# Phase-2 schedule rework: earlier projection of token batches, four output slots for the expert blocks, and a new order of work on the GpSimd queue

A Trainium2 kernel in raw Bass, reviewed for correctness before it was run.

## The reference

~~~python
import numpy as np
import jax
import jax.numpy as jnp
def _softmax(x, axis=-1):
    return jax.nn.softmax(x, axis=axis)
def _gelu(x):
    return jax.nn.gelu(x, approximate=True)
def _silu(x):
    return jax.nn.silu(x)
def _sigmoid(x):
    return jax.nn.sigmoid(x)
def _layernorm(x, axis=-1, eps=1e-05):
    m = jnp.mean(x, axis=axis, keepdims=True)
    v = jnp.var(x, axis=axis, keepdims=True)
    return (x - m) / jnp.sqrt(v + eps)
def _scatter_add(tgt, idx, src, axis=0):
    return tgt.at[idx].add(src)
def _segment_sum(src, seg, n):
    return jax.ops.segment_sum(src, seg, n)
kernel_name = 'mk_metaformer_d1_conv_nchw384_r2_8828d5'
def setup_inputs(seed: int=0):
    np.random.seed(seed)
    _w = jnp.asarray
    def _rec_inputs():
        import jax
        import jax.numpy as jnp
        _gk = jax.random.key(seed)
        x = -0.0002221 + 1 * jax.random.normal(jax.random.fold_in(_gk, 1), (1, 192, 128, 128), jnp.float32)
        return x
    x = _rec_inputs()
    def _L0_conv_setup():
        import jax, jax.numpy as jnp
        import numpy as np
        from jax import lax
        EPS_LN = 1e-05
        EPS_NORM = 1e-12
        NUM_HEADS = 8
        key = jax.random.key(seed)
        ks = jax.random.split(key, 5)
        b, c, h, w = (1, 192, 128, 128)
        return {'x': jax.random.normal(ks[0], (b, c, h, w), dtype=jnp.float32), 'spatial_interaction': jax.random.uniform(ks[1], (b, 1, h, w), dtype=jnp.float32), 'ln_w': jnp.ones((c,), dtype=jnp.float32), 'ln_b': jnp.zeros((c,), dtype=jnp.float32), 'w_qkv': jax.random.normal(ks[2], (3 * c, c), dtype=jnp.float32) * (1.0 / np.sqrt(c)), 'w_dw': jax.random.normal(ks[3], (3 * c, 1, 3, 3), dtype=jnp.float32) * (1.0 / 3.0), 'w_proj': jax.random.normal(ks[4], (c, c), dtype=jnp.float32) * (1.0 / np.sqrt(c)), 'temperature': jnp.ones((NUM_HEADS, 1, 1), dtype=jnp.float32)}
    _L0_conv_all = _L0_conv_setup()
    _L0_conv_in = {k: v for k, v in _L0_conv_all.items() if k in ('spatial_interaction', 'ln_w', 'ln_b', 'w_qkv', 'w_dw', 'w_proj', 'temperature')}
    del _L0_conv_all
    def _L0_ffn_setup():
        import jax, jax.numpy as jnp
        import numpy as np
        NUM_EXPERTS = 4
        TOP_K = 2
        DIM = 192
        HID = 4 * DIM
        key = jax.random.key(seed)
        ks = jax.random.split(key, 5)
        B, S = (16, 1024)
        scale_in = 1.0 / np.sqrt(DIM)
        scale_hid = 1.0 / np.sqrt(HID)
        return {'x': jax.random.normal(ks[0], (B, S, DIM), dtype=jnp.float32), 'gate_w': jax.random.normal(ks[1], (DIM, NUM_EXPERTS), dtype=jnp.float32) * scale_in, 'gate_b': jnp.zeros((NUM_EXPERTS,), dtype=jnp.float32), 'w1': jax.random.normal(ks[2], (NUM_EXPERTS, DIM, HID), dtype=jnp.float32) * scale_in, 'b1': jnp.zeros((NUM_EXPERTS, HID), dtype=jnp.float32), 'w2': jax.random.normal(ks[3], (NUM_EXPERTS, HID, DIM), dtype=jnp.float32) * scale_hid, 'b2': jnp.zeros((NUM_EXPERTS, DIM), dtype=jnp.float32)}
    _L0_ffn_all = _L0_ffn_setup()
    _L0_ffn_in = {k: v for k, v in _L0_ffn_all.items() if k in ('gate_w', 'gate_b', 'w1', 'b1', 'w2', 'b2')}
    del _L0_ffn_all
    return {'x': x, 'L0_conv_spatial_interaction': _L0_conv_in['spatial_interaction'], 'L0_conv_ln_w': _L0_conv_in['ln_w'], 'L0_conv_ln_b': _L0_conv_in['ln_b'], 'L0_conv_w_qkv': _L0_conv_in['w_qkv'], 'L0_conv_w_dw': _L0_conv_in['w_dw'], 'L0_conv_w_proj': _L0_conv_in['w_proj'], 'L0_conv_temperature': _L0_conv_in['temperature'], 'L0_ffn_gate_w': _L0_ffn_in['gate_w'], 'L0_ffn_gate_b': _L0_ffn_in['gate_b'], 'L0_ffn_w1': _L0_ffn_in['w1'], 'L0_ffn_b1': _L0_ffn_in['b1'], 'L0_ffn_w2': _L0_ffn_in['w2'], 'L0_ffn_b2': _L0_ffn_in['b2']}
def reference(x, L0_conv_spatial_interaction, L0_conv_ln_w, L0_conv_ln_b, L0_conv_w_qkv, L0_conv_w_dw, L0_conv_w_proj, L0_conv_temperature, L0_ffn_gate_w, L0_ffn_gate_b, L0_ffn_w1, L0_ffn_b1, L0_ffn_w2, L0_ffn_b2):
    import jax
    import jax.numpy as jnp
    def _L0_conv_ref(x, spatial_interaction, ln_w, ln_b, w_qkv, w_dw, w_proj, temperature):
        import jax, jax.numpy as jnp
        import numpy as np
        from jax import lax
        EPS_LN = 1e-05
        EPS_NORM = 1e-12
        NUM_HEADS = 8
        b, c, h, w = x.shape
        heads = NUM_HEADS
        mu = jnp.mean(x, axis=1, keepdims=True)
        var = jnp.mean((x - mu) ** 2, axis=1, keepdims=True)
        xn = (x - mu) / jnp.sqrt(var + EPS_LN) * ln_w[None, :, None, None] + ln_b[None, :, None, None]
        qkv = jnp.einsum('bchw,oc->bohw', xn, w_qkv)
        qkv = lax.conv_general_dilated(qkv, w_dw, window_strides=(1, 1), padding='SAME', dimension_numbers=('NCHW', 'OIHW', 'NCHW'), feature_group_count=3 * c)
        q, k, v = jnp.split(qkv, 3, axis=1)
        q = q * spatial_interaction
        k = k * spatial_interaction
        v = v * spatial_interaction
        def split_heads(t):
            return t.reshape(b, heads, c // heads, h * w)
        q, k, v = (split_heads(q), split_heads(k), split_heads(v))
        q = q / jnp.maximum(jnp.linalg.norm(q, axis=-1, keepdims=True), EPS_NORM)
        k = k / jnp.maximum(jnp.linalg.norm(k, axis=-1, keepdims=True), EPS_NORM)
        attn = jnp.einsum('bhcn,bhdn->bhcd', q, k) * temperature[None]
        attn = jax.nn.softmax(attn, axis=-1)
        out = jnp.einsum('bhcd,bhdn->bhcn', attn, v)
        out = out.reshape(b, c, h, w)
        out = jnp.einsum('bchw,oc->bohw', out, w_proj)
        return out
    def _L0_ffn_ref(x, gate_w, gate_b, w1, b1, w2, b2):
        import jax, jax.numpy as jnp
        import numpy as np
        NUM_EXPERTS = 4
        TOP_K = 2
        DIM = 192
        HID = 4 * DIM
        scores = jnp.einsum('bsd,de->bse', x, gate_w) + gate_b
        probs = jax.nn.softmax(scores, axis=-1)
        topk_vals, topk_idx = jax.lax.top_k(probs, TOP_K)
        mask = jnp.sum(jax.nn.one_hot(topk_idx, NUM_EXPERTS, dtype=probs.dtype), axis=-2)
        masked = probs * mask
        masked = masked / (jnp.sum(masked, axis=-1, keepdims=True) + 1e-09)
        h = jax.nn.gelu(jnp.einsum('bsd,edh->ebsh', x, w1) + b1[:, None, None, :], approximate=False)
        y = jnp.einsum('ebsh,ehd->ebsd', h, w2) + b2[:, None, None, :]
        out = jnp.einsum('bse,ebsd->bsd', masked, y)
        return out
    def _gn(v, G=32, eps=1e-05):
        B_, C_, H_, W_ = v.shape
        g = v.reshape(B_, G, C_ // G, H_, W_)
        m = jnp.mean(g, axis=(2, 3, 4), keepdims=True)
        s = jnp.var(g, axis=(2, 3, 4), keepdims=True)
        return ((g - m) / jnp.sqrt(s + eps)).reshape(v.shape)
    def _ln_c(v, eps=1e-06):
        m = jnp.mean(v, axis=1, keepdims=True)
        s = jnp.var(v, axis=1, keepdims=True)
        return (v - m) / jnp.sqrt(s + eps)
    def _ln_t(v, eps=1e-05):
        m = jnp.mean(v, axis=-1, keepdims=True)
        s = jnp.var(v, axis=-1, keepdims=True)
        return (v - m) / jnp.sqrt(s + eps)
    def _to_tokens(v):
        B_, C_, H_, W_ = v.shape
        return v.reshape(B_, C_, H_ * W_).transpose(0, 2, 1)
    def _from_tokens(t, like):
        B_, C_, H_, W_ = like.shape
        return t.transpose(0, 2, 1).reshape(B_, C_, H_, W_)
    x = x + _L0_conv_ref(_ln_c(x), L0_conv_spatial_interaction, L0_conv_ln_w, L0_conv_ln_b, L0_conv_w_qkv, L0_conv_w_dw, L0_conv_w_proj, L0_conv_temperature)
    t = _to_tokens(x)
    t = t + _L0_ffn_ref(_ln_t(t), L0_ffn_gate_w, L0_ffn_gate_b, L0_ffn_w1, L0_ffn_b1, L0_ffn_w2, L0_ffn_b2)
    x = _from_tokens(t, x)
    return x
_drawn_inputs = setup_inputs
def setup_inputs(seed=0):
    import zlib
    import numpy as np
    out = dict(_drawn_inputs(seed))
    spreads = {'L0_conv_ln_w': (1.0, 0.2),
     'L0_conv_ln_b': (0.0, 0.296),
     'L0_conv_temperature': (1.0, 0.6),
     'L0_ffn_gate_b': (0.0, 0.1),
     'L0_ffn_b1': (0.0, 0.1),
     'L0_ffn_b2': (0.0, 0.1)}
    factors = {}
    for name, (base, spread) in spreads.items():
        noise = np.random.default_rng([zlib.crc32(name.encode()), seed]).standard_normal(out[name].shape)
        drawn = base * np.exp(spread * noise) if base else spread * noise
        out[name] = jnp.asarray(drawn.astype(out[name].dtype))
    for name, factor in factors.items():
        out[name] = (out[name] * factor).astype(out[name].dtype)
    return out
~~~

## The kernel before

This version passed the check below.

Parts that the change does not touch are left out, as marked.

~~~python
import concourse.bass as bass
from concourse import mybir
from contextlib import ExitStack
FP32 = mybir.dt.float32
F32R = mybir.dt.float32r
ALU = mybir.AluOpType
ACT = mybir.ActivationFunctionType
AX = mybir.AxisListType.X
C = 192
H = W = 128
ROWS = 4
TOK = ROWS * W
NB = H // ROWS
CA = 128
CB = C - CA
G2 = C // 2
HEADS = 8
HD = C // HEADS
E = 4
HID = 4 * C
CH = HID // 128
NCH = E * CH
LAG = 2
ZT = [(0, 128), (128, 128), (256, 128), (384, G2), (480, G2)]
QK = 3
KX = 3
CV, RV = 12, 8
GV = C // 2 // CV
KV, MV = CV * (RV + 2), CV * RV
PE_TAPS = [[0, 1, 2], [0, 1], [0, 1]]
DVE_TAPS = [[3, 4, 5, 6, 7], [2, 3, 4, 5, 6, 7], [2, 3, 4, 5, 6, 7]]
POOL_TAP = 8
HEAD_START = 3
CX = C + E
CY = CX + E
C3 = 3 * C + E
ZM = [128, 128, 128, C // 2, C // 2 + E]
CID, CG = 2 * CA, 2 * CA + 1
CW = CG + E
PIECE = 3 * 128
W1C = 4 * 128
BATCH = 4
NT = BATCH * ROWS
BIG = float(1 << 20)
EPS_C, EPS_LN, EPS_NORM, EPS_GATE = 1e-6, 1e-5, 1e-12, 1e-9
NEG = -1e30
class Step:
# ... lines 48 to 65 left out
    def within(self, lo, hi):
        return not self.static or lo <= self.val <= hi
def wait(eng, sem, value):
    if isinstance(value, int) and value <= 0:
        return
    eng.wait_ge(sem, value)
def steps(eng, emit, first, last, lo, hi, setup=None):
    assert (hi - lo) % 2 == 1
    for n in range(first, lo):
# ... lines 75 to 82 left out
def build(nc, x, spat, ln_w, ln_b, w_qkv, w_dw, w_proj, temperature, gate_w, gate_b, w1, b1, w2, b2, out):
    top = ExitStack()
    with top:
        def sb(stack, name, shape, dt=FP32):
            return stack.enter_context(nc.sbuf_tensor(name, shape, dt))
        def sem(name):
            return top.enter_context(nc.semaphore(name))
        u_dram = nc.dram_tensor("u_scratch", (E, H * W), FP32, kind="Internal").ap()
        xtok_dram = nc.dram_tensor("xtok_scratch", (H, W, C), FP32, kind="Internal").ap()
        v_dram = nc.dram_tensor("v_scratch", (2, H + 2, G2, W), FP32, kind="Internal").ap()
        v_view = v_dram.rearrange("g r p w -> p g r w")
        vc_dram = nc.dram_tensor("vc_scratch", (2, H, G2, W), FP32, kind="Internal").ap()
        w1s_dram = nc.dram_tensor("w1s_scratch", (E, 128, CH, W1C), FP32, kind="Internal").ap()
# ... lines 96 to 109 left out
        banks = [top.enter_context(nc.psum_tensor(f"bank{n}", [128, 512], FP32)) for n in range(8)]
# ... lines 111 to 122 left out
        with p1:
# ... lines 124 to 189 left out
            FIRST, LAST, LO, HI = -2, NB + 2, 5, NB - 6
# ... lines 191 to 201 left out
            PIECES_AT = {1: (0, 4), 2: (4, 8), NB - 5: (8, 12), NB - 4: (12, 16), NB - 2: (16, 20), NB: (20, 24)}
            LOAD_AT = {0: 0, 3: 1, NB - 3: 2, NB - 1: 3}
            FIRST_PIECE = (0, N_W1 // 2, N_W1, N_W1 + 4)
# ... lines 205 to 211 left out
            N_LD_Q, N_LD_W = 7, 13
            @blk.sync
            def _(sp):
# ... lines 215 to 262 left out
                def store_piece(n):
# ... lines 264 to 266 left out
                    for buf, o in ((wph, 0), (wpl, 128)):
                        sp.dma_start(w1s_dram[e, :, 3 * h:3 * h + 3, at + o:at + o + 128],
                                     buf[:, n % 4, :].bitcast(FP32).rearrange("p (m n) -> p m n", m=3)).then_inc(st_w[n % 4], 16)
                def step(i):
# ... lines 271 to 290 left out
                    for n, g in pieces_of(i - 1):
                        if n < N_W1:
                            store_piece(n)
                    if i.static and i.val in LOAD_AT:
                        load_experts(LOAD_AT[i.val])
                steps(sp, step, FIRST, LAST, LO, HI)
# ... lines 297 to 303 left out
            def _(pool):
# ... lines 305 to 328 left out
                def step(i):
# ... lines 330 to 344 left out
                    if b.within(0, NB - 1):
# ... lines 346 to 360 left out
                        pool.wait_ge(r_ok, 2 * b.val + 2)
                    if i.static and i.val == NB:
                        for ct in range(QK):
                            pool.wait_ge(dw_l[ct], n_dve[ct] * (NB - 1))
# ... lines 365 to 373 left out
            def _(act):
# ... lines 375 to 381 left out
                def copy_z(i, ct):
# ... lines 383 to 385 left out
                    if ct < QK:
                        wait(act, dw_l[ct], n_dve[ct] * (i.val - 1))
                        wait(act, dw_t, QK * (i.val - 2) + ct + 1)
                        nc.scalar.activation(zwin[i.par][:, ct, 2:6, 1:W + 1],
                                             zb[(i.par + ct) % 2][:, :].rearrange("p (r w) -> p r w", w=W),
                                             ACT.Identity, bias=bz[:, ct:ct + 1]).then_inc(z_a, 1)
                    else:
                        if ct == QK:
                            wait(act, st_v, 48 * i.val)
                        nc.scalar.activation(zv[0:m, ct - QK, :], zb[(i.par + ct) % 2][0:m, :], ACT.Identity,
                                             bias=bz[0:m, ct:ct + 1]).then_inc(z_a, 1)
                def act_tap(n, ct):
                    lo, hi = slots(n)
                    ky, kx = divmod(POOL_TAP, KX)
                    if n.static and n.val == NB:
                        act.wait_ge(row_z, 1)
                    wait(act, qs_ok, QK * (n.val - 1) + ct + 1)
                    nc.scalar.activation(last_tap[:, ct, lo:hi, :], zwin[n.par][:, ct, ky + lo:ky + hi, kx:kx + W], ACT.Identity,
                                         scale=wdw[:, ct, POOL_TAP:POOL_TAP + 1]).then_inc(lt_a, 1)
                def step(i):
# ... lines 406 to 427 left out
                    if (i - 1).within(0, NB):
                        act.wait_ge(z_a, 5 * min(i.val, NB) if i.static else 5 * i.val)
                        act_tap(i - 1, 0)
                    if n.within(0, NB):
# ... lines 432 to 483 left out
            def _(dve):
                def window_ready(n):
                    if n.within(0, NB - 1):
                        dve.wait_ge(z_a, 5 * n.val + QK)
                    wait(dve, carry, n.val)
                    if n.static and n.val == NB:
                        dve.wait_ge(row_z, 1)
                def tap(n, ct, k):
# ... lines 492 to 494 left out
                    if k == 0:
                        wait(dve, qs_ok, QK * (n.val - 1) + ct + 1)
                        dve.wait_ge(dw_t, QK * n.val + ct + 1)
                        before = db[(n.par + ct) % 2][:, lo * W:hi * W].rearrange("p (r w) -> p r w", w=W)
                    else:
                        dve.wait_ge(dw_l[ct], n_dve[ct] * n.val + k)
                        before = a
# ... lines 502 to 580 left out
            def _(pe):
                pe.wait_ge(const, 9)
                def dw(n, ct):
                    lo, hi = slots(n)
                    if ct == 0:
                        if n.within(0, NB - 1):
                            pe.wait_ge(z_a, 5 * n.val + QK)
                        wait(pe, carry, n.val)
                        if n.static and n.val == NB:
                            pe.wait_ge(row_z, 1)
                    if ct == 2 or not (n.static and n.val == 0):
                        last_n, last_ct = (n, 0) if ct == 2 else (n - 1, ct + 1)
                        pe.wait_ge(dw_l[last_ct], n_dve[last_ct] * last_n.val + 1)
                    for k, tap in enumerate(PE_TAPS[ct]):
# ... lines 595 to 611 left out
                def gram(n, t):
                    lo, hi = slots(n)
                    if lo <= t < hi:
                        c = tile_no(n, t)
                        pe.wait_ge(q_a, c + 1)
                        first = n.static and n.val == 0 and t == lo
                        final = n.static and n.val == NB
                        for g in (0, 1):
                            last = nc.tensor.matmul(gb[0:G2, g * G2:g * G2 + G2], qk_tok[:, t % 2, G2 * g:G2 * g + G2],
                                                    qk_tok[:, t % 2, C + G2 * g:C + G2 * g + G2],
                                                    start=(first and g == 0), stop=final, skip_group_check=True)
                        last.then_inc(gr_t, 1)
                def z(i, ct):
# ... lines 625 to 634 left out
                def step(i):
# ... lines 636 to 639 left out
                    if has_i:
                        pe.wait_ge(tn_dup, i.val + 1)
                        wait(pe, xt_a, 2 * min(i.val + 2, NB) if i.static else 2 * i.val + 4)
                        for h in (0, 1):
                            for t in range(ROWS):
# ... lines 645 to 651 left out
                    if b.within(0, NB - 1):
                        pe.wait_ge(ld_x[b.par], 48 * b.half + 48)
                        if i.static:
                            wait(pe, lo_ok, 2 * i.val + 2)
                            wait(pe, xt_a, 2 * b.val)
                        else:
                            pe.wait_ge(lo_ok, 2 * i.val + 2)
                        for t in range(ROWS):
# ... lines 660 to 711 left out
        with pv:
# ... lines 713 to 726 left out
            UNITS, PER = 8 * GV, 4
# ... lines 728 to 732 left out
            BS_L = 4
# ... lines 734 to 768 left out
            def _(pool):
# ... lines 770 to 777 left out
                def build(q):
                    h, g = divmod(q, GV)
                    wait(pool, bl_ok, q - 1)
                    for ky in range(3):
                        out = bsum[:, q % 2, :, :] if ky == 0 else bterm[:, :, :]
                        if ky:
                            pool.wait_ge(bs_l, BS_L * q + 2 * ky - 1 if ky == 1 else BS_L * q + 3)
                        ins = nc.gpsimd.tensor_tensor(out, band[:, ky, None, :].to_broadcast([KV, 3, MV]),
                                                      wcol[:, h, g, 3 * ky:3 * ky + 3, None].to_broadcast([KV, 3, MV]), ALU.mult)
                        ins.then_inc(bs_l, 1)
                        if ky:
                            pool.wait_ge(bs_l, BS_L * q + 2 * ky)
                            last = nc.gpsimd.tensor_tensor(bsum[:, q % 2, :, :], bsum[:, q % 2, :, :], bterm[:, :, :], ALU.add)
                            last.then_inc(bs_l if ky == 1 else bs_ok, 1)
                build(0)
                pool.wait_ge(at_v, 1)
# ... lines 794 to 834 left out
            def _(dve):
# ... lines 836 to 870 left out
                for u in range(UNITS):
                    if u and u % PER == 0:
                        band_lo(u // PER)
                    z_rest(u)
# ... lines 875 to 904 left out
        NG = NB // BATCH
        LIST = H * W + TOK
        DUMMY = E * LIST
        N_ROWS = DUMMY + 3 * TOK
        DUMP = H * W
        QUOTA = [2 * BATCH * (g + 1) - (E - 1) for g in range(NG - 1)] + [2 * NB + E - 1]
        NBLK = [q - p for q, p in zip(QUOTA, [0] + QUOTA)]
        B0 = [sum(NBLK[:g]) for g in range(NG)]
        NJ = QUOTA[-1]
        group_of_block = [g for g in range(NG) for _ in range(NBLK[g])]
        MAXB = max(max(NBLK), NB)
        LN_D, NORM_D, GATE_D, POS_D = 1, 2, 3, 4
        n_a = 2 * BATCH + POS_D
        n_beats = n_a + NJ + 2
        block_at = [None] * n_beats
        proj_at, gate_at = [None] * n_beats, [None] * n_beats
        for J in range(NJ):
            block_at[n_a + J] = J
        for s in range(NB):
            b, i = divmod(s, BATCH)
            proj_at[s if b < 2 else n_a + i if b == 2 else n_a + B0[b] - 16 + 2 * i] = s
        for n, s in enumerate(proj_at):
            if s is not None and s % BATCH == BATCH - 1:
                gate_at[n + GATE_D] = s // BATCH
        assert sorted(s for s in proj_at if s is not None) == list(range(NB))
        def at(table, n):
            return table[n] if 0 <= n < n_beats else None
        p2 = ExitStack()
        with p2:
            xs_dram = nc.dram_tensor("xs_scratch", (N_ROWS, CW), FP32, kind="Internal").ap()
            acc_dram = nc.dram_tensor("acc_scratch", (H * W + TOK, C), FP32, kind="Internal").ap()
            w1b = sb(p2, "w1b", [128, 2, CH, W1C], F32R)
            vd = sb(p2, "vd", [128, 2, 2, ROWS, W])
            xtok2 = sb(p2, "xtok2", [128, 2, ROWS, CX])
            x1 = sb(p2, "x1", [128, 3, ROWS, CX])
            XN = 2 * BATCH
# ... lines 941 to 973 left out
            stop = sb(p2, "stop", [128, E])
            tge = sb(p2, "tge", [128, 2, MAXB, E])
            tdl = sb(p2, "tdl", [128, E])
            tv = sb(p2, "tv", [128, 3, MAXB])
            b2b = sb(p2, "b2b", [128, E, C])
            b2w = sb(p2, "b2w", [128, 2, ROWS, C])
            wt = sb(p2, "wt", [128, 4, ROWS])
            tix = sb(p2, "tix", [128, 4, ROWS], mybir.dt.uint32)
            xs = sb(p2, "xs", [128, 2, ROWS, CW])
            xh_a = sb(p2, "p2xh_a", [CA, 2, TOK], F32R)
            xl_a = sb(p2, "p2xl_a", [CA, 2, TOK], F32R)
            x_c = sb(p2, "p2x_c", [128, 2, TOK], F32R)
            hf = sb(p2, "hf", [128, 3, TOK])
            hh = sb(p2, "hh", [128, 3, TOK], F32R)
            hl = sb(p2, "hl", [128, 3, TOK], F32R)
            yo = sb(p2, "yo", [128, 2, ROWS, C])
            FD = 4
            fin = xn[:, :, :, :].rearrange("p s t c -> p (s t c)")[:, 0:FD * ROWS * C].rearrange("p (s t c) -> p s t c", s=FD, t=ROWS)
            fin_a = x1[:, :, :, :].rearrange("p s t c -> p (s t c)")[:, 0:FD * TOK].rearrange("p (s n) -> p s n", s=FD)
            fin_b = vd[0:CB, :, :, :, :].rearrange("p a g r w -> p (a g r w)").rearrange("p (s n) -> p s n", s=FD)
            lb = banks[0:2]
            yb = banks[2:6]
            mb = banks[6:8]
            c2, ld_g = sem("c2"), sem("ld_g")
            ld_v = [sem("ld_v0"), sem("ld_v1")]
            ld_xt = [sem("ld_xt0"), sem("ld_xt1")]
            co_t, x1_ok, bn_l, st_l, rs_v, rs_l, tn2, tn2_id, sr_ok = (sem(s) for s in ("co_t", "x1_ok", "bn_l", "st_l", "rs_v", "rs_l", "tn2", "tn2_id", "sr_ok"))
            ex_in, ex_ok = sem("ex_in"), sem("ex_ok")
            u_ok, ri_ok = sem("u_ok"), sem("ri_ok")
            st_x1 = [sem(f"st_x1{p}") for p in range(3)]
            rt_v, msk_ok, pf_t, pf_ok, idx_ok, gate_ok, tb_ok, st_pad = (sem(s) for s in ("rt_v", "msk_ok", "pf_t", "pf_ok", "idx_ok", "gate_ok", "tb_ok", "st_pad"))
            st_sc = [sem(f"st_sc{p}") for p in range(XN)]
            PER_STEP = 2 * ROWS * 16
            ld_w1 = [[sem(f"ld_w1{p}{h}") for h in (0, 1)] for p in (0, 1)]
            ld_xs = [sem("ld_xs0"), sem("ld_xs1")]
            ac2, hi2, lo2 = sem("ac2"), sem("hi2"), sem("lo2")
            l1, gelu, hh_ok, hl_ok, y_t, y_v = (sem(s) for s in ("l1", "gelu", "hh_ok", "hl_ok", "y_t", "y_v"))
            meta_ok, b2_ok, ya_ok = sem("meta_ok"), sem("b2_ok"), sem("ya_ok")
            st_y = [sem("st_y0"), sem("st_y1")]
            PER_BLOCK = ROWS * 16
            ld_f = [sem(f"ld_f{p}") for p in range(FD)]
            st_a = [sem(f"st_a{p}") for p in range(FD)]
            st_b = [sem(f"st_b{p}") for p in range(FD)]
            ot_t, oa_ok, ob_ok = (sem(s) for s in ("ot_t", "oa_ok", "ob_ok"))
            Y_INC = CH - 1 + ROWS
            N_C2 = 16
            N_PAD = 4
            def second_done(J, k, t=ROWS - 1):
                return Y_INC * J + (k + 1 if k < CH - 1 else CH + t)
            def chunk_free(eng, J, k):
                if k >= 3:
                    eng.wait_ge(y_t, second_done(J, k - 3))
                elif J:
                    eng.wait_ge(y_t, second_done(J - 1, k - 3 + CH))
            def scattered(eng, upto):
                for p in range(XN):
                    wait(eng, st_sc[p], PER_STEP * ((upto + XN - p) // XN))
            def added(eng, J):
                eng.wait_ge(st_y[J % 2], PER_BLOCK * (J // 2 + 1))
            blk = p2.enter_context(nc.Block())
            @blk.sync
            def _(sp):
                exp_of = {}
                def load_prep(s):
                    if s >= 2:
                        sp.wait_ge(co_t, 2 * (s - 1))
                    for g in (0, 1):
                        sp.dma_start(vd[0:G2, s % 2, g, :, :], vc_view[:, g, s * ROWS:s * ROWS + ROWS, :]).then_inc(ld_v[s % 2], 16)
                    sp.dma_start(vd[G2:G2 + E, s % 2, 1, :, :].rearrange("e r w -> e (r w)"), u_dram[:, s * TOK:s * TOK + TOK]).then_inc(ld_v[s % 2], 16)
                    if s >= 2:
                        sp.wait_ge(x1_ok, ROWS * (s - 1))
                    sp.dma_start(xtok2[:, s % 2, :, 0:C], xtok_dram[s * ROWS:s * ROWS + ROWS].rearrange("r p c -> p r c")).then_inc(ld_xt[s % 2], 16)
                def store_x1(s):
                    sp.wait_ge(x1_ok, ROWS * s + ROWS)
                    sp.dma_start(acc_dram[s * TOK:s * TOK + TOK, :].rearrange("(r p) c -> p r c", p=128), x1[:, s % 3, :, 0:C]).then_inc(st_x1[s % 3], 16)
                def load_w1(J, h):
                    if h == 0:
                        g, j = group_of_block[J], J - B0[group_of_block[J]]
                        sp.wait_ge(tb_ok, g + 1)
                        exp_of[J] = sp.value_load(tab[0:1, g, 1, j:j + 1], min_val=0, max_val=E - 1)
# ... lines 1054 to 1062 left out
                def load_xs(J):
                    g = group_of_block[J]
                    j = J - B0[g]
                    sp.wait_ge(tb_ok, g + 1)
                    row = sp.value_load(tab[0:1, g, 0, j:j + 1], min_val=0, max_val=N_ROWS - TOK)
# ... lines 1068 to 1085 left out
                for n in range(n_beats):
                    J = block_at[n]
                    if J is not None and J + 1 < NJ:
                        load_w1(J + 1, 1)
                    for s in (at(proj_at, n + 1),):
                        if s is not None:
                            load_prep(s)
                    s = at(proj_at, n - 1)
                    if s is not None:
                        store_x1(s)
                    if J is not None and J + 2 < NJ:
                        load_w1(J + 2, 0)
                        load_xs(J + 2)
                    if at(gate_at, n - 1) == NG - 1:
                        fill_pads()
                    if n == 2:
                        sp.wait_ge(c2, N_C2)
                        for i in range(3):
                            r = DUMMY + i * TOK
                            sp.dma_start(xs_dram[r:r + TOK, :].rearrange("(p t) c -> p t c", t=ROWS), zrow[:, :, :]).then_inc(st_pad, 16)
                        sp.dma_start(acc_dram[DUMP:DUMP + TOK, :].rearrange("(p t) c -> p t c", t=ROWS), zrow[:, :, 0:C]).then_inc(st_pad, 16)
                    if n == n_a - 1:
                        load_w1(0, 0)
                        load_xs(0)
                        load_w1(0, 1)
                        load_w1(1, 0)
                        load_xs(1)
                added(sp, NJ - 2)
                added(sp, NJ - 1)
                for s in range(NB + FD - 1):
                    if s < NB:
                        load_fin(s)
                    if s >= FD - 1:
                        store_b(s - FD + 1)
                for p in range(FD):
                    sp.wait_ge(st_a[p], 16 * NB // FD)
                    sp.wait_ge(st_b[p], 16 * NB // FD)
            @blk.gpsimd
            def _(pool):
                nc.gpsimd.memset(zrow[:, :, :], 0.0).then_inc(c2, 1)
                nc.gpsimd.memset(tri[:, :, :, :], 1.0).then_inc(c2, 1)
                nc.gpsimd.memset(tri_s[:, :], 1.0).then_inc(c2, 1)
                nc.gpsimd.memset(scan[:, :, :, :], 0.0).then_inc(c2, 1)
                nc.gpsimd.memset(nbv[:, :], 0.0).then_inc(c2, 1)
# ... lines 1130 to 1147 left out
                nc.gpsimd.tensor_scalar(start[:, :], j1[:, 0:E + 1], float(LIST), 0.0, ALU.mult, ALU.add).then_inc(c2, 1)
                def scatter(b, part, parts):
                    pool.wait_ge(tn2_id, BATCH * (b + 1))
                    pool.wait_ge(gate_ok, b + 1)
                    pool.wait_ge(idx_ok, b + 1)
                    for t in range(part * NT // parts, (part + 1) * NT // parts):
                        s = b * BATCH + t // ROWS
                        src = xn[:, s % XN, t % ROWS, :]
                        for h in (0, 1):
                            nc.gpsimd.indirect_dma_start(xs_dram, bass.IndirectOffsetOnAxis(ap=idx[:, h, b * NT + t:b * NT + t + 1], axis=0),
                                                         src, None).then_inc(st_sc[s % XN], 16)
                def add_block(J):
                    pool.wait_ge(meta_ok, J + 1)
                    if J == B0[group_of_block[J]]:
                        for p in range(3):
                            pool.wait_ge(st_x1[p], 16 * ((BATCH * (group_of_block[J] + 1) + 2 - p) // 3))
                        if J == B0[NG - 1]:
                            pool.wait_ge(st_pad, 16 * (N_PAD + E))
                    if J:
                        added(pool, J - 1)
                    for t in range(ROWS):
                        pool.wait_ge(y_v, ROWS * J + t + 1)
                        nc.gpsimd.indirect_dma_start(acc_dram, bass.IndirectOffsetOnAxis(ap=tix[:, J % 4, t:t + 1], axis=0),
                                                     yo[:, J % 2, t, :], None, compute_op=ALU.add).then_inc(st_y[J % 2], 16)
                def inverse_std(s):
                    pool.wait_ge(st_l, s + 1)
                    nc.gpsimd.tensor_tensor(rstd2[:, s % 2, 0, :], mv2[:, s % 2, :, 1], pw[:, 2, :], ALU.add).then_inc(rs_v, 1)
                    pool.wait_ge(rs_v, s + 1)
                    nc.gpsimd.tensor_tensor(rstd2[:, s % 2, 1, :], rstd2[:, s % 2, 0, :], pw[:, 0, :], ALU.pow).then_inc(rs_l, 1)
                for n in range(n_beats):
                    for part in (1, 2, 3):
                        b = at(gate_at, n - 1 - part)
                        if b is not None:
                            scatter(b, part, 4)
                    s = at(proj_at, n - LN_D)
                    if s is not None:
                        inverse_std(s)
                    b = at(gate_at, n - 1)
                    if b is not None:
                        scatter(b, 0, 4)
                    J = at(block_at, n - 1)
                    if J is not None:
                        add_block(J)
            @blk.scalar
            def _(act):
                exp_of = {}
                def chunk(J, k):
                    c = CH * J + k
                    if k == 0:
                        g = group_of_block[J]
                        act.wait_ge(tb_ok, g + 1)
                        exp_of[J] = act.value_load(tab[0:1, g, 1, J - B0[g]:J - B0[g] + 1], min_val=0, max_val=E - 1)
                    act.wait_ge(l1, c + 1)
                    wait(act, hl_ok, c - 2)
                    nc.scalar.activation(hf[:, k % 3, :], lb[k % 2][:, :], ACT.Gelu, bias=b1_col[:, bass.ds(exp_of[J] * CH + k, 1)]).then_inc(gelu, 1)
                    act.wait_ge(gelu, c + 1)
                    chunk_free(act, J, k)
                    nc.scalar.activation(hh[:, k % 3, :], hf[:, k % 3, :], ACT.Copy).then_inc(hh_ok, 1)
                def bias(J, t):
                    act.wait_ge(meta_ok, J + 1)
                    if J >= 2:
                        act.wait_ge(y_v, ROWS * (J - 2) + t + 1)
                    nc.scalar.activation(b2w[:, J % 2, t, :], b2b[:, bass.ds(exp_of[J], 1), :].rearrange("p a c -> p (a c)"), ACT.Copy,
                                         scale=wt[:, J % 4, t:t + 1]).then_inc(b2_ok, 1)
                act.wait_ge(ld_g, 32)
                act.wait_ge(c2, N_C2)
                for n in range(n_beats):
                    J = block_at[n]
                    for k in range(CH):
                        if J is not None:
                            chunk(J, k)
                            if 1 <= k <= ROWS:
                                bias(J, k - 1)
                        if k == 1 and gate_at[n] is not None:
                            act.wait_ge(ex_in, gate_at[n] + 1)
                            nc.scalar.activation(rt[:, 2, :, :], rt[:, 1, :, :], ACT.Exp).then_inc(ex_ok, 1)
                        nxt = at(block_at, n + 1)
                        if k == 2 and nxt is not None:
                            act.wait_ge(ac2, 2 * nxt + 1)
                            wait(act, l1, CH * (nxt - 1))
                            nc.scalar.activation(xh_a[:, nxt % 2, :], mb[0][:, :], ACT.Copy).then_inc(hi2, 1)
                            act.wait_ge(ac2, 2 * nxt + 2)
                            nc.scalar.activation(x_c[:, nxt % 2, :], mb[1][:, :], ACT.Copy).then_inc(hi2, 1)
                        s = at(proj_at, n - NORM_D)
                        if k == 5 and s is not None:
                            act.wait_ge(tn2, s + 1)
                            nc.scalar.activation(xn[:, s % XN, :, C:CID], xn[:, s % XN, :, CA:C], ACT.Copy)
# ... lines 1235 to 1242 left out
            def _(dve):
# ... lines 1244 to 1341 left out
                def place(b):
# ... lines 1343 to 1350 left out
                    if b == 0:
                        link(nc.vector.memset(scan[:, 0, SC0, :], 0.0))
                    else:
                        link(nc.vector.tensor_copy(scan[:, 0, SC0, :], scan[:, 1, SC0 + NT, :]))
                    yield
# ... lines 1356 to 1436 left out
                    yield
                    dve.wait_ge(tb_ok, g + 1)
                    link(nc.vector.tensor_copy(start[:, 0:E], stop[:, :]))
                    yield
                def meta(J):
                    g = group_of_block[J]
                    dve.wait_ge(tb_ok, g + 1)
                    e = dve.value_load(tab[0:1, g, 1, J - B0[g]:J - B0[g] + 1], min_val=0, max_val=E - 1)
                    dve.wait_ge(ld_xs[J % 2], 16 * (J // 2 + 1))
                    if J >= 4:
                        added(dve, J - 4)
                        dve.wait_ge(b2_ok, ROWS * (J - 3))
                    nc.vector.tensor_copy(wt[:, J % 4, :], xs[:, J % 2, :, bass.ds(e + CG, 1)].rearrange("p t a -> p (t a)"))
                    nc.vector.tensor_copy(tix[:, J % 4, :], xs[:, J % 2, :, CID]).then_inc(meta_ok, 1)
                def expert_out(J):
                    if J >= 2:
                        added(dve, J - 2)
                    def upper(t):
                        dve.wait_ge(y_t, second_done(J, CH - 1, t))
                        dve.wait_ge(b2_ok, ROWS * J + t + 1)
                        nc.vector.scalar_tensor_tensor(out=yo[:, J % 2, t, :], in0=yb[t][:, 0:C], scalar=wt[:, J % 4, t:t + 1],
                                                       in1=b2w[:, J % 2, t, :], op0=ALU.mult, op1=ALU.add).then_inc(ya_ok, 1)
                    def lower(t):
                        dve.wait_ge(ya_ok, ROWS * J + t + 1)
                        nc.vector.scalar_tensor_tensor(out=yo[:, J % 2, t, :], in0=yb[t][:, C:2 * C], scalar=wt[:, J % 4, t:t + 1],
                                                       in1=yo[:, J % 2, t, :], op0=ALU.mult, op1=ALU.add).then_inc(y_v, 1)
                    upper(0)
                    for t in range(1, ROWS):
                        upper(t)
                        lower(t - 1)
                    lower(ROWS - 1)
                def some(work, n):
                    for _ in range(n):
                        next(work, None)
                nc.vector.reciprocal(rinv[:, :], rs_all[:, :]).then_inc(ri_ok, 1)
                dve.wait_ge(ri_ok, 1)
                for n in range(n_beats):
                    J, prev, nxt = block_at[n], at(block_at, n - 1), at(block_at, n + 1)
                    s = at(proj_at, n - LN_D)
                    old = at(proj_at, n - NORM_D)
                    gate_b, pos_b = at(gate_at, n + 1), at(gate_at, n - 1)
                    if gate_b is not None:
                        gate_next = gate(gate_b)
                    places = place(pos_b) if pos_b is not None else iter(())
                    for k in range(CH):
                        if k == 0:
                            if s is not None:
                                if pos_b is not None:
                                    dve.wait_ge(pf_t, pos_b + 1)
                                add_tokens(s)
                            some(places, 1)
                        if k == 1 and prev is not None:
                            expert_out(prev)
                        if k == 3 and nxt is not None:
                            if J is None:
                                some(places, 99)
                            dve.wait_ge(hi2, 2 * nxt + 2)
                            nc.vector.tensor_tensor(xl_a[:, nxt % 2, :], mb[0][:, :], xh_a[:, nxt % 2, :].bitcast(FP32), ALU.subtract).then_inc(lo2, 1)
# ... lines 1495 to 1497 left out
                        if J is not None:
                            c = CH * J + k
                            dve.wait_ge(hh_ok, c + 1)
                            chunk_free(dve, J, k)
                            nc.vector.tensor_tensor(hl[:, k % 3, :], hf[:, k % 3, :], hh[:, k % 3, :].bitcast(FP32), ALU.subtract).then_inc(hl_ok, 1)
                        if s is not None:
                            if k == 3:
                                moments_1(s)
                            if k == 4:
                                moments_2(s)
                        if k == 2 and old is not None:
                            normalise(old)
                        if k == 5 and gate_b is not None:
                            some(gate_next, 3)
                        if gate_at[n] is not None:
                            some(gate_next, (0, 0, 0, 5, 3, 99)[k])
                        some(places, (0, 2, 4, 5, 6, 99)[k])
                for s in range(NB):
                    dve.wait_ge(ot_t, 2 * s + 2)
                    wait(dve, st_b[s % FD], 16 * (s // FD))
                    nc.vector.tensor_copy(fin_b[:, s % FD, :], banks[2 * (s % FD) + 1][0:CB, :]).then_inc(ob_ok, 1)
            @blk.tensor
            def _(pe):
                exp_of = {}
                def first(J, k):
                    c = CH * J + k
                    if k == 0:
                        pe.wait_ge(lo2, 2 * J + 2)
                    if k % 3 == 0:
                        pe.wait_ge(ld_w1[J % 2][k // 3], 16 * (J // 2 + 1))
                    wait(pe, gelu, c - 1)
# ... lines 1529 to 1533 left out
                def second(J, k):
                    c = CH * J + k
                    if k == 0:
                        g = group_of_block[J]
                        exp_of[J] = pe.value_load(tab[0:1, g, 1, J - B0[g]:J - B0[g] + 1], min_val=0, max_val=E - 1)
                    e = exp_of[J]
                    w = w2_hl[:, bass.ds(e * CH + k, 1), :].rearrange("p a n -> p (a n)")
                    pe.wait_ge(hl_ok, c + 1)
                    for t in range(ROWS):
                        if k == 0 and J:
                            pe.wait_ge(y_v, ROWS * (J - 1) + t + 1)
                        cols = slice(t * 128, t * 128 + 128)
                        nc.tensor.matmul(yb[t][:, 0:2 * C], hh[:, k % 3, cols], w, start=(k == 0), stop=False, skip_group_check=True)
                        last = nc.tensor.matmul(yb[t][:, 0:C], hl[:, k % 3, cols], w[:, 0:C], start=False, stop=(k == CH - 1), skip_group_check=True)
                        if t == ROWS - 1 or k == CH - 1:
                            last.then_inc(y_t, 1)
                def slot_free(n):
                    s, b = at(proj_at, n), at(gate_at, n)
                    if s is not None:
                        pe.wait_ge(x1_ok, ROWS * s + ROWS)
# ... lines 1554 to 1562 left out
                def project(s):
                    pe.wait_ge(ld_v[s % 2], 48 * (s // 2 + 1))
                    for t in range(ROWS):
                        for g in (0, 1):
                            rows = G2 + E * g
                            last = nc.tensor.matmul(mb[t // 2][:, t % 2 * CY:t % 2 * CY + CY], vd[0:rows, s % 2, g, t, :], mt[0:rows, g, :],
                                                    start=(g == 0 and t % 2 == 0), stop=(g == 1), skip_group_check=True)
                        if t % 2:
                            last.then_inc(co_t, 1)
# ... lines 1572 to 1591 left out
                for n in range(n_beats):
                    J, prev, nxt = block_at[n], at(block_at, n - 1), at(block_at, n + 1)
                    for k in range(CH):
                        if J is not None:
# ... lines 1596 to 1599 left out
                        elif J is not None:
                            second(J, k - LAG)
                        if k == 2 and nxt is not None:
                            turn(nxt, n)
                    s, b = proj_at[n], gate_at[n]
                    if s is not None or b is not None:
                        if nxt is not None:
                            pe.wait_ge(lo2, 2 * nxt + 2)
                        else:
                            slot_free(n - 1)
                    if s is not None:
# ... lines 1611 to 1616 left out
_INS = ["x", "L0_conv_spatial_interaction", "L0_conv_ln_w", "L0_conv_ln_b", "L0_conv_w_qkv", "L0_conv_w_dw",
        "L0_conv_w_proj", "L0_conv_temperature", "L0_ffn_gate_w", "L0_ffn_gate_b", "L0_ffn_w1", "L0_ffn_b1",
        "L0_ffn_w2", "L0_ffn_b2"]
def kernel(**inputs):
# ... lines 1621 to 1626 left out
    for name in _INS:
        a = _np.ascontiguousarray(inputs[name])
        arrays[f"in_{name}_dram"] = a
        args.append(nc.dram_tensor(f"in_{name}_dram", a.shape, _mybir.dt.from_np(a.dtype), kind="ExternalInput").ap())
    out = nc.dram_tensor("out_0_dram", (1, C, H, W), _mybir.dt.float32, kind="ExternalOutput").ap()
# ... lines 1632 to 1635 left out
~~~

## The change

The change moves the third batch's projection ahead of the first expert block and brings later batches four beats forward. That lets each later batch's scatter into the expert lists be spread over eight beats instead of four. The expert output buffer `yo` and its semaphores go from two slots to four, so VectorE need not wait for the accumulate DMA of two blocks back. On the GpSimd queue, inverse deviations and accumulate DMAs now go ahead of scatters, and once blocks run the inverse deviation is computed one beat later.

~~~diff
--- before.py
+++ after.py
@@ -921,9 +921,9 @@
         for J in range(NJ):
             block_at[n_a + J] = J
         for s in range(NB):
             b, i = divmod(s, BATCH)
-            proj_at[s if b < 2 else n_a + i if b == 2 else n_a + B0[b] - 16 + 2 * i] = s
+            proj_at[s if b < 3 else n_a + B0[b] - 20 + 2 * i] = s
         for n, s in enumerate(proj_at):
             if s is not None and s % BATCH == BATCH - 1:
                 gate_at[n + GATE_D] = s // BATCH
         assert sorted(s for s in proj_at if s is not None) == list(range(NB))
@@ -985,9 +985,10 @@
             x_c = sb(p2, "p2x_c", [128, 2, TOK], F32R)
             hf = sb(p2, "hf", [128, 3, TOK])
             hh = sb(p2, "hh", [128, 3, TOK], F32R)
             hl = sb(p2, "hl", [128, 3, TOK], F32R)
-            yo = sb(p2, "yo", [128, 2, ROWS, C])
+            YN = 4
+            yo = sb(p2, "yo", [128, YN, ROWS, C])
             FD = 4
             fin = xn[:, :, :, :].rearrange("p s t c -> p (s t c)")[:, 0:FD * ROWS * C].rearrange("p (s t c) -> p s t c", s=FD, t=ROWS)
             fin_a = x1[:, :, :, :].rearrange("p s t c -> p (s t c)")[:, 0:FD * TOK].rearrange("p (s n) -> p s n", s=FD)
             fin_b = vd[0:CB, :, :, :, :].rearrange("p a g r w -> p (a g r w)").rearrange("p (s n) -> p s n", s=FD)
@@ -1008,9 +1009,9 @@
             ld_xs = [sem("ld_xs0"), sem("ld_xs1")]
             ac2, hi2, lo2 = sem("ac2"), sem("hi2"), sem("lo2")
             l1, gelu, hh_ok, hl_ok, y_t, y_v = (sem(s) for s in ("l1", "gelu", "hh_ok", "hl_ok", "y_t", "y_v"))
             meta_ok, b2_ok, ya_ok = sem("meta_ok"), sem("b2_ok"), sem("ya_ok")
-            st_y = [sem("st_y0"), sem("st_y1")]
+            st_y = [sem(f"st_y{p}") for p in range(YN)]
             PER_BLOCK = ROWS * 16
             ld_f = [sem(f"ld_f{p}") for p in range(FD)]
             st_a = [sem(f"st_a{p}") for p in range(FD)]
             st_b = [sem(f"st_b{p}") for p in range(FD)]
@@ -1028,9 +1029,9 @@
             def scattered(eng, upto):
                 for p in range(XN):
                     wait(eng, st_sc[p], PER_STEP * ((upto + XN - p) // XN))
             def added(eng, J):
-                eng.wait_ge(st_y[J % 2], PER_BLOCK * (J // 2 + 1))
+                eng.wait_ge(st_y[J % YN], PER_BLOCK * (J // YN + 1))
             blk = p2.enter_context(nc.Block())
             @blk.sync
             def _(sp):
                 exp_of = {}
@@ -1109,10 +1110,10 @@
                         load_xs(0)
                         load_w1(0, 1)
                         load_w1(1, 0)
                         load_xs(1)
-                added(sp, NJ - 2)
-                added(sp, NJ - 1)
+                for J in range(NJ - YN, NJ):
+                    added(sp, J)
                 for s in range(NB + FD - 1):
                     if s < NB:
                         load_fin(s)
                     if s >= FD - 1:
@@ -1167,28 +1168,25 @@
                         added(pool, J - 1)
                     for t in range(ROWS):
                         pool.wait_ge(y_v, ROWS * J + t + 1)
                         nc.gpsimd.indirect_dma_start(acc_dram, bass.IndirectOffsetOnAxis(ap=tix[:, J % 4, t:t + 1], axis=0),
-                                                     yo[:, J % 2, t, :], None, compute_op=ALU.add).then_inc(st_y[J % 2], 16)
+                                                     yo[:, J % YN, t, :], None, compute_op=ALU.add).then_inc(st_y[J % YN], 16)
                 def inverse_std(s):
                     pool.wait_ge(st_l, s + 1)
                     nc.gpsimd.tensor_tensor(rstd2[:, s % 2, 0, :], mv2[:, s % 2, :, 1], pw[:, 2, :], ALU.add).then_inc(rs_v, 1)
                     pool.wait_ge(rs_v, s + 1)
                     nc.gpsimd.tensor_tensor(rstd2[:, s % 2, 1, :], rstd2[:, s % 2, 0, :], pw[:, 0, :], ALU.pow).then_inc(rs_l, 1)
                 for n in range(n_beats):
-                    for part in (1, 2, 3):
-                        b = at(gate_at, n - 1 - part)
-                        if b is not None:
-                            scatter(b, part, 4)
-                    s = at(proj_at, n - LN_D)
+                    s = at(proj_at, n - LN_D if n <= n_a else n - LN_D - 1)
                     if s is not None:
                         inverse_std(s)
-                    b = at(gate_at, n - 1)
-                    if b is not None:
-                        scatter(b, 0, 4)
                     J = at(block_at, n - 1)
                     if J is not None:
                         add_block(J)
+                    for part in range(8):
+                        b = at(gate_at, n - 1 - part)
+                        if b is not None and (b >= 2 or part < 4):
+                            scatter(b, part, 4 if b < 2 else 8)
             @blk.scalar
             def _(act):
                 exp_of = {}
                 def chunk(J, k):
@@ -1448,19 +1446,19 @@
                         dve.wait_ge(b2_ok, ROWS * (J - 3))
                     nc.vector.tensor_copy(wt[:, J % 4, :], xs[:, J % 2, :, bass.ds(e + CG, 1)].rearrange("p t a -> p (t a)"))
                     nc.vector.tensor_copy(tix[:, J % 4, :], xs[:, J % 2, :, CID]).then_inc(meta_ok, 1)
                 def expert_out(J):
-                    if J >= 2:
-                        added(dve, J - 2)
+                    if J >= YN:
+                        added(dve, J - YN)
                     def upper(t):
                         dve.wait_ge(y_t, second_done(J, CH - 1, t))
                         dve.wait_ge(b2_ok, ROWS * J + t + 1)
-                        nc.vector.scalar_tensor_tensor(out=yo[:, J % 2, t, :], in0=yb[t][:, 0:C], scalar=wt[:, J % 4, t:t + 1],
+                        nc.vector.scalar_tensor_tensor(out=yo[:, J % YN, t, :], in0=yb[t][:, 0:C], scalar=wt[:, J % 4, t:t + 1],
                                                        in1=b2w[:, J % 2, t, :], op0=ALU.mult, op1=ALU.add).then_inc(ya_ok, 1)
                     def lower(t):
                         dve.wait_ge(ya_ok, ROWS * J + t + 1)
-                        nc.vector.scalar_tensor_tensor(out=yo[:, J % 2, t, :], in0=yb[t][:, C:2 * C], scalar=wt[:, J % 4, t:t + 1],
-                                                       in1=yo[:, J % 2, t, :], op0=ALU.mult, op1=ALU.add).then_inc(y_v, 1)
+                        nc.vector.scalar_tensor_tensor(out=yo[:, J % YN, t, :], in0=yb[t][:, C:2 * C], scalar=wt[:, J % 4, t:t + 1],
+                                                       in1=yo[:, J % YN, t, :], op0=ALU.mult, op1=ALU.add).then_inc(y_v, 1)
                     upper(0)
                     for t in range(1, ROWS):
                         upper(t)
                         lower(t - 1)
@@ -1509,9 +1507,9 @@
                             normalise(old)
                         if k == 5 and gate_b is not None:
                             some(gate_next, 3)
                         if gate_at[n] is not None:
-                            some(gate_next, (0, 0, 0, 5, 3, 99)[k])
+                            some(gate_next, (0, 0, 4, 4, 99, 0)[k])
                         some(places, (0, 2, 4, 5, 6, 99)[k])
                 for s in range(NB):
                     dve.wait_ge(ot_t, 2 * s + 2)
                     wait(dve, st_b[s % FD], 16 * (s // FD))
~~~

## The check

The check is the build for the chip, then a run in the instruction-level simulator with its race detector on. The run must end, and the outputs must be finite and agree with the reference within bounds. The ways it can end:

A. it passes
B. a data race: two accesses to the same memory (SBUF, PSUM or DRAM) that nothing orders, a PSUM bank conflict among them
C. a semaphore race: a wait that different increments can meet, or an increment or clear that is not ordered with a wait and can change what the wait sees
D. deadlock or hang: instructions wait on each other for ever, whether the build finds the cycle, the simulator stops, or the run times out
E. NaN or inf turns up in an output or on the way
F. wrong values: finite, but they differ from the reference by more than the check allows
G. a read of memory that was never written or still holds another tile's data, or an access out of bounds
H. the build refuses the kernel: no space, an operand or instruction that the hardware rules do not allow, or a check of the builder such as low-precision accumulation
I. the chip stops the program with an error

## The review, before the run

**Schedule numbers.** `NBLK` is 5, 8×6, 14, so `B0` is 0, 5, 13, 21, 29, 37, 45, 53. `NJ` is 67, `n_a` is 12 and `n_beats` is 81. After the change `proj_at[n] = n` for n = 0..11. Batch 3 projects at beats 13, 15, 17, 19, batch 4 at 21..27, and batch 7 at 45..51. Gates fall at 6, 10, 14, 22, 30, 38, 46, 54.

**Scatter.** Batches 0 and 1 use four parts at beats 7..10 and 11..14. Batch 2 uses eight parts at 15..22, batch 3 uses 23..30, and batch 7 uses 55..62. Ranges never overlap and each t is issued once. `load_xs(B0[b])` is issued at beat `10 + B0[b]`, which is 15, 23, 31, ..., 63, one beat after the last part. Reuse of an `xn` slot also fits: step 16 normalises at beat 23, and step 8 was scattered at 15 and 16. Safe.

**`yo` and `st_y`.** Every `J % 2` on `yo` and `st_y` became `J % YN`. `expert_out(J)` waits `added(dve, J - YN)`. `add_block(J)` still waits `added(pool, J - 1)`, so two blocks never mix increments on one semaphore. SP finally waits for blocks 63..66, one per slot, with thresholds 1024, 1088, 1088, 1088. `tix` and `wt` still have four slots behind `added(dve, J - 4)`. Safe.

**Space.** `yo` grows by 6 KiB per partition. The visible phase-2 tiles plus an estimated 36 KiB for `w2_hl` come to about 144 KiB. Some declarations are not shown, but about 208 KiB is usable, so it probably fits.

**Gate pacing.** The first three gate steps still run at k = 5 of the beat before. ScalarE's Exp at k = 1 precedes VectorE's new steps at k = 2. The old schedule needed `ex_in` within those three steps too, so no new cycle appears.

**PE at beat 11.** `turn(0, 11)` now also meets a projection at beat 10. `slot_free` waits for its `x1_ok`, which VectorE gives at k = 0 of beat 11. Places are drained before the `hi2` wait because `J is None`. Safe.

**Inverse deviation: least trust.** The selector is `s = at(proj_at, n - LN_D if n <= n_a else n - LN_D - 1)`. At n = 12 it reads index 11. At n = 13 it reads 13 − 2 = 11 again. `proj_at[11]` is 11 because batch 2 now projects at 8..11. So `inverse_std(11)` is emitted twice.

The second call's `wait_ge(st_l, 12)` already holds. It rewrites `rstd2[:, 1, 0, :]` and raises `rs_v` to 13. Its `wait_ge(rs_v, 12)` was met by the first call, so it does not order this write before the `ALU.pow` that reads it. The `pow` then rewrites `rstd2[:, 1, 1, :]` and raises `rs_l` to 13.

On VectorE, `normalise(11)` runs at beat 13, k = 2. Its body is not shown. If it waits `rs_l >= 12`, as the counting suggests, the first call releases it. Nothing orders its read of slot 1 against the second write of the same bytes.

The surplus stays. For s = 12 both `rs_v >= 13` and `rs_l >= 13` hold before `inverse_std(12)` starts at Pool beat 15. `normalise(12)` may therefore read slot 0 while Pool writes it, or get the value of step 10. Every later step has the same off-by-one. The old kernel used `n - LN_D` throughout and called each step once.

**Kind of failure.** All `rs_v` and `rs_l` increments come from one in-order queue, so the semaphore values themselves are not ambiguous. A surplus increment cannot block a `wait_ge`. `rstd2` was written before, so the read is not of uninitialised memory. The duplicate recomputes the same value, so wrong numbers would need bad timing at later steps. A happens-before detector should report unordered accesses to `rstd2` whatever the timing.

Chances: A 4%, B 80%, C 5%, D 4%, E 1%, F 3%, G 1%, H 2%, I 0%.

Forecast: B

## The result

The version failed with a data race.

~~~text
RaceCondition: Single-core race (core 0)
WRITE(rstd2) without proper synchronization with prior op READ(rstd2) which is Pool instruction #639, but this WRITE is only synchronized with Pool instructions through #638.
Prior Instruction I-9950 :  PL TensorTensor wait:S[rs_v]>=12 out=[dt.float32@rstd2_set+12:[[16, 128], [1, 4]]] in=[dt.float32@rstd2_set+8:[[16, 128], [1, 4]], dt.float32@pw_set:[[12, 128], [1, 4]]] op=AluOpType.pow  update:S[rs_l]++1
Current Instruction I-9979 :  PL TensorTensor wait:S[st_l]>=12 out=[dt.float32@rstd2_set+8:[[16, 128], [1, 4]]] in=[dt.float32@mv2_set+9:[[16, 128], [2, 4]], dt.float32@pw_set+8:[[12, 128], [1, 4]]] op=AluOpType.add  update:S[rs_v]++1
~~~

## The repair

A later version passed the same check. Against the failing version:

~~~diff
--- before.py
+++ after.py
@@ -1170,20 +1170,21 @@
                         pool.wait_ge(y_v, ROWS * J + t + 1)
                         nc.gpsimd.indirect_dma_start(acc_dram, bass.IndirectOffsetOnAxis(ap=tix[:, J % 4, t:t + 1], axis=0),
                                                      yo[:, J % YN, t, :], None, compute_op=ALU.add).then_inc(st_y[J % YN], 16)
                 def inverse_std(s):
                     pool.wait_ge(st_l, s + 1)
                     nc.gpsimd.tensor_tensor(rstd2[:, s % 2, 0, :], mv2[:, s % 2, :, 1], pw[:, 2, :], ALU.add).then_inc(rs_v, 1)
                     pool.wait_ge(rs_v, s + 1)
                     nc.gpsimd.tensor_tensor(rstd2[:, s % 2, 1, :], rstd2[:, s % 2, 0, :], pw[:, 0, :], ALU.pow).then_inc(rs_l, 1)
                 for n in range(n_beats):
-                    s = at(proj_at, n - LN_D if n <= n_a else n - LN_D - 1)
-                    if s is not None:
+                    seen = n - LN_D if n <= n_a else n - LN_D - 1
+                    s = at(proj_at, seen)
+                    if s is not None and (seen < n_a) == (n <= n_a):
                         inverse_std(s)
                     J = at(block_at, n - 1)
                     if J is not None:
                         add_block(J)
                     for part in range(8):
                         b = at(gate_at, n - 1 - part)
                         if b is not None and (b >= 2 or part < 4):
                             scatter(b, part, 4 if b < 2 else 8)
             @blk.scalar
~~~

## Why

**The fault.** Two edits meet at one beat. The first is the schedule line `proj_at[s if b < 3 else n_a + B0[b] - 20 + 2 * i] = s`, which gives `proj_at[8..11]` the steps 8 to 11. The second is the GpSimd selector `s = at(proj_at, n - LN_D if n <= n_a else n - LN_D - 1)`.

With `n_a = 2 * BATCH + POS_D = 12` and `LN_D = 1`, the selector reads index 11 at n = 12 (12 − 1) and index 11 again at n = 13 (13 − 2). A lag that grows by one at a seam reads the index before the seam twice. `proj_at[11]` is now 11, so `inverse_std(11)` is emitted twice. In the old schedule batch 2 sat at beats 12 to 15 and `proj_at[11]` was None, so by arithmetic the selector alone would have repeated nothing there (not run).

**How the message comes about.** Both printed instructions belong to s = 11. The prior one waits `S[rs_v]>=12`, which is `rs_v, s + 1`. The current one waits `S[st_l]>=12`, which is `st_l, s + 1`. The offsets agree: s % 2 = 1 puts `rstd2[:, 1, 0, :]` at +8 and `rstd2[:, 1, 1, :]` at +12.

1. The first call's add writes +8 and raises `rs_v`.
2. The first call's `ALU.pow` waits for that, then reads +8 and writes +12. It is Pool instruction #639 in the message.
3. At n = 13 the second call's add waits only `st_l >= 12`, already met, and overwrites +8.

Between the two calls, no wait shown on Pool depends on the completion of the first pow. Pool has waited on `rs_v >= 12`, raised by the add before it. That fits "only synchronized with Pool instructions through #638", if #638 is that add. The second write therefore has no order against the first pow's read, which is the reported pair.

**The repair.** The index is named `seen`, and the call gains the conjunct `(seen < n_a) == (n <= n_a)`.

- For n ≤ 12, `seen` is at most 11, so both sides are true.
- At n = 13, `seen` is 11 while n > 12. The sides differ and the duplicate is dropped.
- From n = 14, `seen` is at least 12 and both sides are false.

Each step is now handled exactly once. The conjunct is the whole cure; the name `seen` only avoids writing the expression twice. This removes the cause and does not merely silence the checker. The second write is gone, and `rs_v` and `rs_l` each get one increment per step again, so the thresholds `s + 1` mean what they say.

Nothing else differs between the failing and passing versions. The four `yo` slots, the `st_y` semaphores, the eight-part scatter and the gate pacing are not part of the fault.

**Not settled.** The detector reports one pair. Whether VectorE's `normalise` also raced, through the surplus `rs_l` count, depends on a body left out above. No output of the failing version is shown, so its numerical effect is unknown.

## On a chip

The reported pair itself is probably harmless: the Trainium skill's page "GPSIMD Engine Reference" says a core starts the next Pool instruction once it finishes its own share of the last, and both instructions cover the same 128 partitions, so each core would read before it overwrites. The lasting surplus on `rs_v` and `rs_l` is the greater danger, since from step 12 a wait for `s + 1` can pass one call early and a VectorE reader could take stale deviations. That rests on the code and on a `normalise` wait that is left out; no chip run is shown.

## The review in hindsight

The review was right in letter and cause. The deciding step was evaluating the selector on both sides of its seam: "At n = 12 it reads index 11. At n = 13 it reads 13 − 2 = 11 again." It then checked that `proj_at[11]` was occupied in the new schedule, which made the repeat a real second call.

One real flaw is small. For the duplicate call it named the second add against the second pow, and the second write against VectorE's read in `normalise(11)`; for s = 12 it named `normalise(12)` reading slot 0 while Pool writes it. The tool reported a nearer pair on Pool: the first pow's read of `rstd2[:, 1, 0, :]` against the second add's write. That pair needs no unseen line. `inverse_std` shows an add that waits only on `st_l`, and nothing shown makes Pool wait for the pow's own increment of `rs_l` in between. Resting the case partly on the unshown `normalise` was weaker than necessary.

## What to carry to other kernels

When a lag in a software pipeline changes at some beat, evaluate the index on both sides of the seam: a lag that grows repeats an index, and one that shrinks skips one. Then check whether the table is occupied there, because another edit to the schedule may have filled a slot that used to be empty. A stage run twice with the same thresholds breaks counted semaphores: its waits are already met, so they do not order its writes, and each later threshold on a semaphore it raises can be reached one call early. On GpSimd, queue order is no substitute for a wait; here the detector asked for one between two Pool instructions that touch the same bytes.
